# A change to a kernel

A Trainium2 kernel in raw Bass for eight cores. Each change is traced through the code before it is run; then its result is given, and at the end why.

## The inputs

From the reference program:

~~~python
kernel_name = 'mk_xattn_seq_d4_seqx_r8_eb9bf3'
~~~

The reference program's inputs, by name, type and shape, before any split over the cores:

~~~text
x: float32 [8, 100, 256]
ctx_1024: float32 [8, 1444, 128]
pos_1xS: int32 [1, 100]
mask_BxS2_bk0: bool [8, 1444]
mask_BxS_ik0: int32 [8, 100]
L0_xattn_ln_q_g: float32 [256]
L0_xattn_ln_q_b: float32 [256]
L0_xattn_Wq: float32 [256, 1024]
L0_xattn_Wkv: float32 [128, 2048]
L0_xattn_Wo: float32 [1024, 256]
L0_xattn_attn_gate: float32 [1]
L0_xattn_ln_ff_g: float32 [256]
L0_xattn_ln_ff_b: float32 [256]
L0_xattn_W1: float32 [256, 1024]
L0_xattn_W2: float32 [1024, 256]
L0_xattn_ff_gate: float32 [1]
L1_xattn_ln_in_w: float32 [256]
L1_xattn_ln_post_attn_w: float32 [256]
L1_xattn_ln_post_cross_w: float32 [256]
L1_xattn_v_qkv: float32 [256, 768]
L1_xattn_l_qkv: float32 [256, 768]
L1_xattn_v_dense: float32 [256, 256]
L1_xattn_l_dense: float32 [256, 256]
L1_xattn_cq_w: float32 [256, 128]
L1_xattn_ckv_w: float32 [128, 256]
L1_xattn_cdense_w: float32 [128, 256]
L1_xattn_v_gate: float32 [256, 688]
L1_xattn_v_up: float32 [256, 688]
L1_xattn_v_down: float32 [688, 256]
L1_xattn_l_gate: float32 [256, 688]
L1_xattn_l_up: float32 [256, 688]
L1_xattn_l_down: float32 [688, 256]
L2_xattn_W_mem: float32 [256, 128]
L2_xattn_W_gate: float32 [256, 512]
L2_xattn_b_gate: float32 [256]
L2_xattn_norm_w: float32 [256]
L3_xattn_W_mem: float32 [256, 128]
L3_xattn_W_gate: float32 [256, 512]
L3_xattn_b_gate: float32 [256]
L3_xattn_norm_w: float32 [256]
~~~

## The kernel

This version passes the check below. Parts that the changes do not touch are left out, as marked.

~~~python
import numpy as np
import concourse.bass as bass
from concourse import mybir
from contextlib import ExitStack
FP32 = mybir.dt.float32
FP32R = mybir.dt.float32r
U8 = mybir.dt.uint8
I32 = mybir.dt.int32
ALU = mybir.AluOpType
ACT = mybir.ActivationFunctionType
AX = mybir.AxisListType
CORES = 8
P = 128
S, D = 100, 256
C = D // P
SK, DM = 1444, 128
HEADS = 16
DH0 = 64
F0 = HEADS * DH0
M0 = F0 // P
HD1, CHD1 = 16, 8
FF1 = 688
FC1 = -(-FF1 // P)
BIG = 3.0e38
CAUSAL = 1.0e30
FMAX = 3.4e38
CHUNKS, FULL = 12, 10
TAIL = (SK - FULL * P) // 2
assert FULL * P + 2 * TAIL == SK
PIECES = [(0, 512), (512, 1024), (1024, SK)]
NP = len(PIECES)
def chunk_rows(c):
    return P if c < FULL else TAIL
def chunk_start(c):
    return c * P if c < FULL else FULL * P + (c - FULL) * TAIL
BLOCKS = [(P, 0, 4), (P, 4, 8), (P, 8, FULL), (TAIL, FULL, CHUNKS)]
UNITS0 = [[P] * 4, [P] * 3, [P] * 3, [P, P, HEADS * S - 12 * P]]
QUADS = 4
ROUNDS = HEADS // QUADS
HQ = P // QUADS
EARLY = (3, 2, 9)
RING = 3
FILL0 = (-1, -1, -1, 0, 1, 3, 5, 6, 7)
TILES1 = ROUNDS * CHUNKS
CVW = 2 * HQ - 2 * CHD1
# ... lines 46 to 49 left out
REST_SLOT = 2 * QUADS - 1
MAX_ROW = 3 * CHD1
# ... lines 52 to 56 left out
QP = 4
GU = [[0, 1, 2], [3, 4], [5]]
VEC = {n: k for k, n in enumerate(
    ["ln_q_g", "ln_q_b", "ln_ff_g", "ln_ff_b", "ln_in", "ln_cross", "ln_post", "n2", "n3", "b2", "b3"])}
SIGNS = 2 * len(VEC)
NVEC = SIGNS + 3 + ROUNDS
VAR_BANK = [1, 1, 1, 1, 7, 4, 4]
TOKEN_COL = {2: 0, 5: 1}
def build_layers(nc, ins, out):
    ctx = ExitStack()
    with ctx:
        def sb(name, shape, dt=FP32):
            return ctx.enter_context(nc.sbuf_tensor(name, shape, dt))
        def sem(name):
            return ctx.enter_context(nc.semaphore(name))
        x = sb("x", [P, C, S])
        xc = sb("xc", [P, C, S])
        xn = sb("xn", [P, C, S])
        xe = sb("xe", [P, 2, C, S])
        rstd = sb("rstd", [P, S])
        mean0 = sb("mean0", [P, S])
        wo_mean = sb("wo_mean", [P, M0])
        rtok = sb("rtok", [P, 2])
        lm = sb("lm", [P, S])
        vm = sb("vm", [P, S])
        cossin = sb("cossin", [P, 2, S])
        vec = sb("vec", [P, NVEC])
        ident = sb("ident", [P, P])
        avg = sb("avg", [P, P])
# ... lines 86 to 88 left out
        eps5 = sb("eps5", [P, 1])
        eps6 = sb("eps6", [P, 1])
        warm = sb("warm", [P, 16])
        tgate = sb("tgate", [P, 2])
        negmin3 = sb("negmin3", [P, 8, NP])
        negmax = sb("negmax", [P, 8])
        den = sb("den", [P, 8])
        den3 = sb("den3", [P, NP])
        rdn = sb("rdn", [P, 8])
        rec16 = sb("rec16", [P, 2, HEADS])
        diag = sb("diag", [P, 4, P])
        rbc = sb("rbc", [P, 512])
        big8 = sb("big8", [P, M0, S])
        rawT = sb("rawT", [P, SK])
# ... lines 103 to 105 left out
        bias = sb("bias", [P, SK])
        qr = sb("qr", [P, 2, HEADS * S], FP32R)
        pt = sb("pt", [P, RING, 2, 512], FP32R)
        ptm = sb("ptm", [P, RING * QUADS * S])
# ... lines 110 to 118 left out
        wmemT = sb("wmemT", [P, 2, D])
        wgate = sb("wgate", [P, 2, 4, D])
        ps = ctx.enter_context(nc.psum_tensor("ps", [P, 8, 512], FP32))
# ... lines 122 to 174 left out
        probs = wide[0:S, 1, :]
        qm = flat[:, 0:S]
        oT = flat[:, 100:200]
        gate = flat[:, 400:600].rearrange("p (c t) -> p c t", c=C)
        fused = flat[:, 600:800].rearrange("p (c t) -> p c t", c=C)
        def vcol(name, c):
            return vec[:, 2 * VEC[name] + c:2 * VEC[name] + c + 1]
        token_of = vec[0:S, SIGNS:SIGNS + 1]
        q_lo_rows, q_sign = (vec[:, SIGNS + n:SIGNS + n + 1] for n in range(1, 3))
        def round_rows(r):
            return vec[:, SIGNS + 3 + r:SIGNS + 4 + r]
# ... lines 186 to 189 left out
        mean_mm, centred, squared, var_mm = sem("mean_mm"), sem("centred"), sem("squared"), sem("var_mm")
        std_ok, norm_step, norm_ok = sem("std_ok"), sem("norm_step"), sem("norm_ok")
        tok_std, tok_ok, gfold = sem("tok_std"), sem("tok_ok"), sem("gfold")
        gates_ok, q0_odd, pos_ok, cossin_mm, cossin_ok, vm_ok = (
            sem(n) for n in ("gates_ok", "q0_odd", "pos_ok", "cossin_mm", "cossin_ok", "vm_ok"))
        DENSE = ["q0", "o0", "f1", "f2", "qk", "rt", "vt", "d1", "cq", "cd", "gu", "dn",
                 "qm2", "qm3", "mc2", "mc3", "g2", "g3"]
        mm = {n: sem(f"{n}_mm") for n in DENSE}
        ev = {n: sem(f"{n}_ev") for n in DENSE if n not in ("o0", "rt", "cq", "gu", "mc2", "mc3")}
        xe_l = sem("xe_l")
        ATT = ["q_mm", "q_hi", "q_lo", "t_hi", "t_lo", "n_hi", "n_lo", "bias", "s_mm", "s_neg", "nmax", "p_exp", "rden",
# ... lines 201 to 205 left out
        rope, kbd_ok, kbd_p, sa_s, sa_x, sa_den, sa_e, sa_t, sa_pt, sa_pv, sa_rec, sa_rb = (
            sem(n) for n in ("rope", "kbd_ok", "kbd_p", "sa_s", "sa_x", "sa_den", "sa_e", "sa_t", "sa_pt", "sa_pv",
                             "sa_rec", "sa_rb"))
        wo_sums = sem("wo_sums")
        sa_made, fold_mm, fold_ok = sem("sa_made"), sem("fold_mm"), sem("fold_ok")
        gu_silu, gu_h, gu_v = sem("gu_silu"), sem("gu_h"), sem("gu_v")
        AM = {l: {n: sem(f"a{l}_{n}") for n in ["s_mm", "nmax", "p_exp", "rden", "t_mm", "pt_a", "pt_v",
                                                "pv_mm", "rb_mm", "rb_sb", "o_ev"]} for l in (2, 3)}
        fuse = sem("fuse")
        stored = sem("stored")
        def wait(eng, s, n):
            if n > 0:
                eng.wait_ge(s, n)
        def unit_index(g, u):
            return sum(len(x_) for x_ in UNITS0[:g]) + u
        def unit_col(g, u):
            return P * unit_index(g, u)
        def slot0(g, u):
            return 4 * (g % 2) + u
        def plan0(k):
            if k == 0:
                pieces = [(1, u, j) for u in range(len(UNITS0[1])) for j in range(NP)]
                return list(zip(FILL0, pieces))
            if k == len(UNITS0) - 1:
                return []
            pieces = [(k + 1, u, j) for u in range(len(UNITS0[k + 1])) for j in range(NP)]
            n = len(pieces)
            return [(m * 8 // n, it) for m, it in enumerate(pieces)]
        EXPS = [4, 8, 9, 10]
        EXP_LAG = 1
        C0_STEP = 6
        RDEN0, RB0, COSSIN = 1, 8, 4
        def piece1(n):
            return *ROWS1[n // NP], n % NP
        def slot1(n):
            r, u = ROWS1[n // NP]
            return REST_SLOT if r is None else QUADS * (r % 2) + u
        def bank1(t):
            return 3 + t % RING if t < WIDE1 else (3 + t - WIDE1) % (2 * RING)
        STEPS1 = TILES1 // STEP1
        def pieces_by(t):
            return min(PIECES1, AHEAD1 + t + 1 + min(1, max(t, 0) // 4))
        def pieces1(t):
            return range(pieces_by(t - 1), pieces_by(t))
        NEG_STEP = {}
# ... lines 251 to 255 left out
        def _(sp):
            def ld(dst, src, s):
                sp.dma_start(dst, src).then_inc(load[s], 16)
# ... lines 259 to 293 left out
            def stack(r, n, part):
                for g in range(QUADS):
                    row, of = HQ * g + n * CHD1, HQ * g + r * CHD1
                    ld(kst[row:row + CHD1, r, :].bitcast(FP32), part[of:of + CHD1, :].bitcast(FP32), f"kst{r}")
            sp.wait_ge(k_one, 1)
            sp.wait_ge(k_hi, NP)
            stack(0, 0, khi)
            stack(0, 2, khi)
            sp.wait_ge(k_fin, NP)
            stack(0, 1, klo)
            for r in range(1, ROUNDS):
# ... lines 305 to 312 left out
            for e in range(2):
                ld(wdown[:, e, 0:FC1 - 1, :],
                   ins["down"][e, 0:(FC1 - 1) * P, :].rearrange("(c p) n -> p c n", p=P), "down")
                ld(wdown[0:FF1 % P, e, FC1 - 1, :], ins["down"][e, (FC1 - 1) * P:FF1, :], "down")
            sp.wait_ge(norm_ok, 2 * 4)
            sp.dma_start(out, x[:, :, :]).then_inc(stored, 16)
            sp.wait_ge(stored, 16)
        @block.tensor
        def _(pe):
            def mean():
                pe.wait_ge(load["x"], 16)
                pe.wait_ge(consts, 1)
                for c in range(C):
                    last = pe.matmul(ps[:, 0, 0:S], avg[:, :], x[:, c, :], start=c == 0, stop=c == C - 1)
                last.then_inc(mean_mm, 1)
            def var(n):
                pe.wait_ge(squared, n + 1)
                for c in range(C):
                    last = pe.matmul(ps[:, VAR_BANK[n], 0:S], avg[:, :], xn[:, c, :], start=c == 0, stop=c == C - 1)
                if n in TOKEN_COL:
                    for c in range(C):
                        last = pe.matmul(ps[0:S, VAR_BANK[n], P:P + 1], xn[:, c, :], avg[:, 0:1],
                                         start=c == 0, stop=c == C - 1)
                last.then_inc(var_mm, 1)
            def dense(dst, ops):
                for n, (w, v) in enumerate(ops):
                    last = pe.matmul(dst, w, v, start=n == 0, stop=n == len(ops) - 1)
                return last
            def k_piece(j):
                k0, k1 = PIECES[j]
                if j == 0:
                    pe.wait_ge(load["l1att"], 64)
                    pe.wait_ge(A0["s_neg"], NP * 13)
                pe.matmul(ps[:, j, 0:k1 - k0], wck[:, :], rawT[:, k0:k1], start=True, stop=True).then_inc(k_mm, 1)
            def cv_tile(t):
                if t == 2:
                    pe.wait_ge(fold_ok, 1)
                for c in range(4 * t, 4 * t + 4):
                    last = pe.matmul(ps[0:chunk_rows(c), 6 + t % 2, (c % 4) * DM:(c % 4 + 1) * DM],
                                     rawT[:, chunk_start(c):chunk_start(c) + chunk_rows(c)], wcv[:, :],
                                     start=True, stop=True)
                last.then_inc(cv_mm, 1)
            def keep_warm(n, bank):
                for _ in range(n):
                    pe.matmul(ps[:, bank, :], qlo[:, 0:P], qlo[:, 0:512], start=True, stop=True)
            def start_clock(n):
                for _ in range(n):
                    pe.matmul(ps[:, 7, 0:P], avg[:, :], ones[:, :], start=True, stop=True)
# ... lines 361 to 365 left out
            start_clock(EARLY[2])
            pe.wait_ge(norm_ok, 2)
            pe.wait_ge(load["wq"], 16)
            for m in range(M0):
# ... lines 370 to 374 left out
            for xq in range(QP):
                if xq % 2 == 0:
                    pe.wait_ge(ev["q0"], xq // 2 + 1)
                    pe.wait_ge(q0_odd, xq // 2 + 1)
                for i in range(2):
# ... lines 380 to 397 left out
            def t0_tile(k, c):
                tt = k * CHUNKS + c
                if c == 0:
                    pe.wait_ge(a["p_exp"], unit_index(k, len(UNITS0[k]) - 1) + 1)
                wait(pe, a["pt_lo"], tt - RING + 1)
                for u in range(len(UNITS0[k])):
                    last = pe.transpose(ps[0:chunk_rows(c), 3 + tt % RING, u * P:(u + 1) * P],
                                        wide[:, slot0(k, u), chunk_start(c):chunk_start(c) + chunk_rows(c)],
                                        ident[:, :])
                last.then_inc(a["t_mm"], 1)
            def pv0_tile(k, c):
                tt, kr, w = k * CHUNKS + c, chunk_rows(c), sum(UNITS0[k])
                for n, block_ in enumerate(BLOCKS):
                    if k == 0 and c == block_[1]:
                        pe.wait_ge(a["n_lo"], n + 1)
                if c == 0:
                    wait(pe, a["o_ev"], k)
                pe.wait_ge(a["pt_lo"], tt + 1)
                for i, (lh, rh) in enumerate([(nhi, pthi), (nhi, ptlo), (nlo, pthi)]):
                    last = pe.matmul(ps[:, 6, 0:w], lh[0:kr, c, :], rh[0:kr, tt % RING, 0:w],
                                     start=c == 0 and i == 0, stop=c == CHUNKS - 1 and i == 2)
                last.then_inc(a["pv_mm"], 1)
            def rb0(k):
                s = slot0(k, 0)
                pe.wait_ge(a["rden"], k + 1)
                wait(pe, a["rb_sb"], k)
                if k == 0:
                    pe.wait_ge(cossin_ok, 1)
                for u, rows in enumerate(UNITS0[k]):
                    last = pe.transpose(ps[:, 7, u * P:u * P + rows],
                                        rdn[0:rows, s + u:s + u + 1].to_broadcast([rows, P]), ident[0:rows, 0:rows])
                last.then_inc(a["rb_mm"], 1)
            def c0_heads(ns):
                for h in ns:
                    r, p_ = DH0 * (h % 2), h // 2
                    last = pe.matmul(ps[r:r + DH0, p_ // 4, (p_ % 4) * S:(p_ % 4 + 1) * S],
                                     wv0[:, h * DH0:(h + 1) * DH0], outT[:, h * S:(h + 1) * S], start=True, stop=True)
                return last
# ... lines 436 to 466 left out
            def o0_rows(first, end):
                for m in range(C):
                    for p_ in range(first, end):
                        last = pe.matmul(ps[:, 4 + m, 0:S], wo[:, p_, m * P:(m + 1) * P], big8[:, p_, :],
                                         start=p_ == 0, stop=p_ == M0 - 1)
                return last
# ... lines 473 to 503 left out
            def experts(w, c0, c1):
                return [(w[:, e, c, c0:c1], xe[:, e, c, :]) for e in range(2) for c in range(C)]
# ... lines 506 to 593 left out
            def neg1_rows(first, count):
                for i in range(count):
                    last = pe.transpose(ps[0:HQ, 7, i * P:(i + 1) * P], negs[:, first + i, :], ident[:, :])
                last.then_inc(b["neg_t"], 1)
            def neg1(r):
                pe.wait_ge(b["nmax"], 1 if r == 0 else r + 2)
                if r == 0:
                    pe.wait_ge(fold_ok, 2)
                neg1_rows(0 if r == 0 else FULL1 + 2 + (r - 1) * FULL1, FULL1 + 1 if r == 0 else FULL1)
            def neg1_rest():
                pe.wait_ge(b["nmax"], 2)
                neg1_rows(FULL1 + 1, 1)
# ... lines 606 to 631 left out
            def den1(r):
                pe.wait_ge(b["pv_cp"], r + 1)
                pe.matmul(ps[:, 7, 0:S], densel[:, r, :], csum[:, r, :], start=r == 0, stop=r == ROUNDS - 1)\
                  .then_inc(b["den_mm"], 1)
# ... lines 636 to 672 left out
            def gu_batch(i):
                for g in range(2):
                    for m in GU[i]:
                        rows = min(P, FF1 - m * P)
                        k = (m - GU[i][0]) * S
                        last = dense(ps[0:rows, 2 * i + g, k:k + S],
                                     [(wgu[:, g, e, c, m * P:m * P + rows], xe[:, e, c, :])
                                      for e in range(2) for c in range(C)])
                    last.then_inc(mm["gu"], 1)
            def down_batch(i):
                pe.wait_ge(gu_v, i + 1)
                for c in GU[i]:
                    rows = min(P, FF1 - c * P)
                    for m in range(C):
                        for e in range(2):
                            last = pe.matmul(ps[:, 6 + m, 0:S], wdown[0:rows, e, c, m * P:(m + 1) * P],
                                             hexp[0:rows, e, c, :], start=c == 0 and e == 0,
                                             stop=c == FC1 - 1 and e == 1)
                return last
# ... lines 692 to 697 left out
            for l in (2, 3):
                a_ = AM[l]
                if l == 2:
                    pe.wait_ge(fold_ok, 2)
                    pe.wait_ge(ev["dn"], 1)
                else:
                    keep_warm(4, 6)
                    pe.wait_ge(gfold, 2 * C + 1)
                    pe.wait_ge(fuse, 2)
                src = x if l == 2 else fused
                dense(ps[:, 3, 0:S], [(wmem[:, l - 2, c, :], src[:, c, :]) for c in range(C)]).then_inc(mm[f"qm{l}"], 1)
                def gate_x(m):
                    for n in range(C):
                        pe.matmul(ps[:, 5 + 2 * m, 0:S], wgate[:, l - 2, n, m * P:(m + 1) * P], x[:, n, :],
                                  start=n == 0, stop=False)
                if l == 2:
                    gate_x(0)
                else:
                    var(5)
                pe.wait_ge(ev[f"qm{l}"], 1)
                for j, (k0, k1) in enumerate(PIECES):
                    pe.matmul(ps[0:S, j, 0:k1 - k0], qm, rawT[:, k0:k1], start=True, stop=True).then_inc(a_["s_mm"], 1)
                if l == 3:
                    pe.wait_ge(norm_ok, 2 * 3)
                    gate_x(0)
                gate_x(1)
                def transposes(j):
                    pe.wait_ge(a_["p_exp"], j + 1)
                    for c in range(4 * j, 4 * j + 4):
                        kr, ks = chunk_rows(c), chunk_start(c)
                        bank = 3 + j if j < 2 else 2 if c < FULL else 1
                        last = pe.transpose(ps[0:kr, bank, (c % 4) * S:(c % 4 + 1) * S], probs[:, ks:ks + kr],
                                            ident[0:S, 0:S])
                    last.then_inc(a_["t_mm"], 1)
                def pv(c0, c1):
                    for c in range(c0, c1):
                        kr = chunk_rows(c)
                        last = pe.matmul(ps[:, 6, 0:S], rawn[0:kr, c, :], ptm[0:kr, c * S:(c + 1) * S],
                                         start=c == 0, stop=c == CHUNKS - 1)
                    return last
                keep_warm(4, 6)
                transposes(0)
                keep_warm(1, 6)
                transposes(1)
                pe.wait_ge(a_["pt_v"], 1)
                pv(0, 4)
                transposes(2)
                pe.wait_ge(a_["pt_v"], 2)
                pv(4, 8)
                pe.wait_ge(a_["rden"], 1)
                pe.transpose(ps[:, 0, 0:S], rdn[0:S, 0:1].to_broadcast([S, P]), ident[0:S, 0:S]).then_inc(a_["rb_mm"], 1)
                pe.wait_ge(a_["pt_a"], 1)
                pe.wait_ge(a_["pt_v"], 3)
                pv(8, CHUNKS).then_inc(a_["pv_mm"], 1)
                keep_warm(2, 3)
                pe.wait_ge(a_["o_ev"], 1)
                for m in range(C):
                    pe.matmul(ps[:, 5 + 2 * m, 0:S], wgate[:, l - 2, 2, m * P:(m + 1) * P], oT, start=False, stop=True)\
                      .then_inc(mm[f"g{l}"], 1)
                for c in range(C):
                    last = pe.matmul(ps[:, 1, c * S:(c + 1) * S], wmemT[:, l - 2, c * P:(c + 1) * P], oT,
                                     start=True, stop=True)
                last.then_inc(mm[f"mc{l}"], 1)
            var(6)
        @block.scalar
        def _(act):
            tables = [0]
            def table(func):
                act.activation(warm[:, tables[0]:tables[0] + 1], eps5[:, 0:1], func)
                tables[0] += 1
            def norm(n, then, centre=False, token=None):
                if centre:
                    act.wait_ge(centred, n + 1)
                    src = xc
                else:
                    if n == 2:
                        act.wait_ge(ev["f2"], 1)
                    elif n == 3:
                        act.wait_ge(ev["d1"], 1)
                    elif n == 4:
                        act.wait_ge(ev["cd"], 1)
                    src = x
                if n < 5:
                    act.activation(xn[:, :, :], src[:, :, :], ACT.Square).then_inc(squared, 1)
                act.wait_ge(var_mm, n + 1)
                act.activation(rstd[:, :], ps[:, VAR_BANK[n], 0:S], ACT.Sqrt, bias=(eps5 if centre else eps6)[:, 0:1])\
                   .then_inc(std_ok, 1)
                if token is not None:
                    act.activation(rtok[0:S, token:token + 1], ps[0:S, VAR_BANK[n], P:P + 1], ACT.Sqrt,
                                   bias=eps6[0:S, 0:1]).then_inc(tok_std, 1)
                if then is not None:
                    table(then)
            def k_hi_piece(j):
                k0, k1 = PIECES[j]
                act.wait_ge(k_mm, j + 1)
                act.activation(khi[:, k0:k1], ps[:, j, 0:k1 - k0], ACT.Copy).then_inc(k_hi, 1)
            def cv_out(t):
                act.wait_ge(cv_mm, t + 1)
                if t == 0:
                    act.wait_ge(A1["made"], 1)
                n = HQ // 2
                for k, (rows, c0, c1) in enumerate([(P, 0, 4)] if t < 2 else [(P, 0, 2), (TAIL, 2, 4)]):
                    bank = ps[0:rows, 6 + t % 2, :].rearrange("p (c g s d) -> p c g s d", c=4, g=QUADS, s=2)
                    for side in range(2):
                        last = act.activation(cvx[0:rows, 4 * t + c0:4 * t + c1, :, side * HQ:side * HQ + n],
                                              bank[:, c0:c1, :, side, :], ACT.Copy)
                    last.then_inc(cv_ok, 1)
# ... lines 805 to 809 left out
            for half in range(2):
                act.wait_ge(mm["q0"], half + 1)
                act.activation(qbd[0:DH0, 4 * half:4 * half + 4, 0, :],
                               ps[0:DH0, 2 + half, 0:4 * S].rearrange("p (m t) -> p m t", m=4), ACT.Copy, scale=DH0 ** -0.5)\
                   .then_inc(ev["q0"], 1)
            def t0_hi(j):
                k0, k1 = PIECES[j]
                act.activation(thi[:, k0:k1], rawT[:, k0:k1], ACT.Copy).then_inc(a["t_hi"], 1)
            def q0_hi(xq):
                act.wait_ge(a["q_mm"], xq + 1)
                act.activation(qhi[:, 4 * S * xq:4 * S * (xq + 1)], ps[:, 4 + xq, 0:4 * S], ACT.Copy).then_inc(a["q_hi"], 1)
            act.wait_ge(load["ctxT"], 16)
            t0_hi(0)
# ... lines 823 to 827 left out
            def p0_exp(g, u):
                s, m = slot0(g, u), UNITS0[g][u]
                act.wait_ge(a["nmax"], unit_index(g, u) + 1)
                act.activation(wide[0:m, s, :], wide[0:m, s, :], ACT.Exp, bias=negmax[0:m, s:s + 1], scale=-1.0,
                               accum_out=den[0:m, s:s + 1]).then_inc(a["p_exp"], 1)
            def pt0_hi(k, c):
                tt, kr, w = k * CHUNKS + c, chunk_rows(c), sum(UNITS0[k])
                wait(act, a["pv_mm"], tt - RING + 1)
                act.wait_ge(a["t_mm"], tt + 1)
                act.activation(pthi[0:kr, tt % RING, 0:w], ps[0:kr, 3 + tt % RING, 0:w], ACT.Copy).then_inc(a["pt_hi"], 1)
            def rb0_out(k):
                w = sum(UNITS0[k])
                wait(act, a["o_ev"], k)
                act.wait_ge(a["rb_mm"], k + 1)
                act.activation(rbc[:, 0:w], ps[:, 7, 0:w], ACT.Copy).then_inc(a["rb_sb"], 1)
            def c0_out(n, first, end):
                act.wait_ge(a["c_mm"], n)
                act.activation(big8[:, first:end, :], ps[:, first // 4, first % 4 * S:(first % 4 + end - first) * S]
                               .rearrange("p (m t) -> p m t", t=S), ACT.Copy).then_inc(a["c_ev"], 1)
# ... lines 847 to 904 left out
            for n in range(4):
# ... lines 906 to 909 left out
                for h in range(4):
                    act.activation(sself[:, n, h * S:(h + 1) * S], ps[0:S, n, h * S:(h + 1) * S], ACT.Exp,
                                   bias=rec16[0:S, 0, 4 * n + h:4 * n + h + 1]).then_inc(sa_e, 1)
            for n in range(4):
                act.wait_ge(sa_t, n + 1)
                act.activation(ptself[:, n, :], ps[0:S, n, 0:4 * S], ACT.Copy).then_inc(sa_pt, 1)
            table(ACT.Sqrt)
            norm(3, ACT.Exp)
            cv_out(2)
            b = A1
            def p1_exp(t):
                kr = chunk_rows(t % CHUNKS)
                wait(act, b["pv_mm"], t - RING1 + 1)
                act.wait_ge(b["st_mm"], t + 1)
                act.activation(pt32[0:kr, t % RING1, 0:QUADS * S], ps[0:kr, bank1(t), 0:QUADS * S], ACT.Exp)\
                   .then_inc(b["p_exp"], 1)
            def pv1_out(r):
                act.wait_ge(b["pv_mm"], CHUNKS * (r + 1))
                act.activation(csum[:, r, :], ps[:, 6, 0:S], ACT.Copy).then_inc(b["pv_cp"], 1)
            for p_ in range(STEPS1 + 1):
                if p_ < STEPS1:
# ... lines 931 to 942 left out
            for l in (2, 3):
                a_ = AM[l]
                if l == 3:
                    table(ACT.Sqrt)
                act.wait_ge(mm[f"qm{l}"], 1)
                act.activation(qm, ps[:, 3, 0:S], ACT.Copy, scale=D ** -0.5).then_inc(ev[f"qm{l}"], 1)
                if l == 3:
                    norm(5, ACT.Exp, token=1)
                act.wait_ge(a_["nmax"], 1)
                for j, (k0, k1) in enumerate(PIECES):
                    act.activation(probs[:, k0:k1], ps[0:S, j, 0:k1 - k0], ACT.Exp, bias=negmax[0:S, 0:1],
                                   scale=1.0 if l == 2 else rtok[0:S, 1:2],
                                   accum_out=den3[0:S, j:j + 1]).then_inc(a_["p_exp"], 1)
                act.wait_ge(a_["t_mm"], 3)
                act.activation(ptm[:, 8 * S:10 * S], ps[:, 2, 0:2 * S], ACT.Copy).then_inc(a_["pt_a"], 1)
                act.wait_ge(a_["rb_mm"], 1)
                act.activation(rbc[:, 0:S], ps[:, 0, 0:S], ACT.Copy).then_inc(a_["rb_sb"], 1)
                table(ACT.Sigmoid)
                for m in range(C):
                    act.wait_ge(mm[f"g{l}"], m + 1)
                    act.activation(gate[:, m, :], ps[:, 5 + 2 * m, 0:S], ACT.Sigmoid, bias=vcol(f"b{l}", m))\
                       .then_inc(ev[f"g{l}"], 1)
            table(ACT.Sqrt)
            norm(6, None)
        @block.vector
        def _(dve):
            steps = [0]
            def chain(ins_):
                steps[0] += 1
                ins_.then_inc(norm_step, 1)
                dve.wait_ge(norm_step, steps[0])
            def both(ap):
                return ap.unsqueeze(1).to_broadcast([P, C, S])
            def centre(n):
                dve.wait_ge(mean_mm, n + 1)
                dve.tensor_tensor(xc[:, :, :], x[:, :, :], both(ps[:, 0, 0:S]), ALU.subtract).then_inc(centred, 1)
            def norm(n, g, bvec=None, src=x, dst=xn):
                dve.wait_ge(std_ok, n + 1)
                chain(dve.reciprocal(rstd[:, :], rstd[:, :]))
                if bvec is not None:
                    for c in range(C):
                        last = dve.scalar_tensor_tensor(xn[:, c, :], src[:, c, :], vcol(g, c), rstd[:, :],
                                                        ALU.mult, ALU.mult)
                    chain(last)
                    for c in range(C):
                        dve.tensor_scalar(xn[:, c, :], xn[:, c, :], vcol(bvec, c), None, ALU.add).then_inc(norm_ok, 1)
                    return
                for c in range(C):
                    dve.scalar_tensor_tensor(dst[:, c, :], src[:, c, :], vcol(g, c), rstd[:, :], ALU.mult, ALU.mult)\
                       .then_inc(norm_ok, 1)
            def operands(name, g):
                dve.wait_ge(ev[name], 1)
                dve.wait_ge(vm_ok, 3)
                for e, m in enumerate((vm, lm)):
                    for c in range(C):
                        last = dve.scalar_tensor_tensor(xe[:, e, c, :], x[:, c, :], vcol(g, c), m[:, :], ALU.mult, ALU.mult)
                last.then_inc(xe_l, 1)
            def deviations(n):
                dve.wait_ge(std_ok, n + 1)
                chain(dve.reciprocal(rstd[:, :], rstd[:, :]))
            def token_deviations(k):
                dve.wait_ge(tok_std, k + 1)
                dve.reciprocal(rtok[0:S, k:k + 1], rtok[0:S, k:k + 1]).then_inc(tok_ok, 1)
            def residual(name, bank, gcol=None):
                dve.wait_ge(mm[name], 1)
                if gcol is None:
                    dve.tensor_tensor(x[:, :, :], ps[:, bank:bank + 2, 0:S], x[:, :, :], ALU.add).then_inc(ev[name], 1)
                else:
                    dve.scalar_tensor_tensor(x[:, :, :], ps[:, bank:bank + 2, 0:S], tgate[:, gcol:gcol + 1], x[:, :, :],
                                             ALU.mult, ALU.add).then_inc(ev[name], 1)
            def k_lo_piece(j):
                k0, k1 = PIECES[j]
                dve.wait_ge(k_hi, j + 1)
                dve.tensor_tensor(klo[:, k0:k1], ps[:, j, 0:k1 - k0], khi[:, k0:k1].bitcast(FP32), ALU.subtract)\
                   .then_inc(k_fin, 1)
# ... lines 1018 to 1028 left out
            def t0_lo(j):
                k0, k1 = PIECES[j]
                dve.wait_ge(a["t_hi"], j + 1)
                dve.tensor_tensor(tlo[:, k0:k1], rawT[:, k0:k1], thi[:, k0:k1].bitcast(FP32), ALU.subtract)\
                   .then_inc(a["t_lo"], 1)
            def q0_lo(xq):
                c0, c1 = 4 * S * xq, 4 * S * (xq + 1)
                dve.wait_ge(a["q_hi"], xq + 1)
                dve.tensor_tensor(qlo[:, c0:c1], ps[:, 4 + xq, 0:4 * S], qhi[:, c0:c1].bitcast(FP32), ALU.subtract)\
                   .then_inc(a["q_lo"], 1)
# ... lines 1039 to 1057 left out
                    dve.tensor_reduce(negmax[0:m, s:s + 1], negmin3[0:m, s, :], AX.X, ALU.min).then_inc(a["nmax"], 1)
            def r0den(g):
                s, e = slot0(g, 0), slot0(g, 0) + len(UNITS0[g])
                dve.wait_ge(a["p_exp"], unit_index(g, len(UNITS0[g]) - 1) + 1)
                wait(dve, a["rb_mm"], g)
                last_rows = UNITS0[g][-1]
                if last_rows < P:
                    dve.reciprocal(rdn[:, s:e - 1], den[:, s:e - 1])
                    dve.reciprocal(rdn[0:last_rows, e - 1:e], den[0:last_rows, e - 1:e]).then_inc(a["rden"], 1)
                else:
                    dve.reciprocal(rdn[:, s:e], den[:, s:e]).then_inc(a["rden"], 1)
            def pt0_lo(k, c):
                tt, kr, w = k * CHUNKS + c, chunk_rows(c), sum(UNITS0[k])
                dve.wait_ge(a["pt_hi"], tt + 1)
                dve.tensor_tensor(ptlo[0:kr, tt % RING, 0:w], ps[0:kr, 3 + tt % RING, 0:w],
                                  pthi[0:kr, tt % RING, 0:w].bitcast(FP32), ALU.subtract).then_inc(a["pt_lo"], 1)
            def o0_ev(k):
                w, c0 = sum(UNITS0[k]), unit_col(k, 0)
                dve.wait_ge(a["pv_mm"], (k + 1) * CHUNKS)
                dve.wait_ge(a["rb_sb"], k + 1)
                dve.tensor_tensor(outT[:, c0:c0 + w], ps[:, 6, 0:w], rbc[:, 0:w], ALU.mult).then_inc(a["o_ev"], 1)
# ... lines 1079 to 1186 left out
            def neg1_out(r):
                dve.wait_ge(b["neg_t"], 1 if r == 0 else r + 2)
                w = QUADS * S if r == 0 else FULL1 * P
                dve.tensor_tensor(qf[0:HQ, r, 0:w], ps[0:HQ, 7, 0:w], qf[0:HQ, r, 0:w].bitcast(FP32), ALU.add)\
                   .then_inc(b["q_z"], 1)
            def neg1_rest_out():
                dve.wait_ge(b["neg_t"], 2)
                rest = ps[0:HQ, 7, 0:HQ * (ROUNDS - 1)].rearrange("p (r c) -> p r c", c=HQ)[:, :, 0:REST1]
                dve.tensor_tensor(qf[0:HQ, 1:ROUNDS, FULL1 * P:QUADS * S], rest,
                                  qf[0:HQ, 1:ROUNDS, FULL1 * P:QUADS * S].bitcast(FP32), ALU.add).then_inc(b["q_z"], 1)
            def u1(r):
                dve.wait_ge(b["pv_cp"], r + 1)
                if r == 0:
                    dve.tensor_scalar(cT, csum[:, r, :], round_rows(r), None, ALU.mult).then_inc(b["u_ok"], 1)
                else:
                    dve.wait_ge(b["u_ok"], r)
                    dve.scalar_tensor_tensor(cT, csum[:, r, :], round_rows(r), cT, ALU.mult, ALU.add).then_inc(b["u_ok"], 1)
# ... lines 1204 to 1229 left out
            for i, ms in enumerate(GU):
                rows, m0, m1 = min(P, FF1 - ms[0] * P), ms[0], ms[-1] + 1
                def tokens(ap):
                    return ap[0:rows].unsqueeze(1).to_broadcast([rows, len(ms), S])
                def bank(g):
                    return ps[0:rows, 2 * i + g, 0:len(ms) * S].rearrange("p (m t) -> p m t", t=S)
                dve.wait_ge(mm["gu"], 2 * i + 1)
                dve.tensor_tensor(gsilu[0:rows, m0:m1, :], bank(0), tokens(rstd[:, :]), ALU.mult).then_inc(gu_h, 1)
                dve.wait_ge(mm["gu"], 2 * i + 2)
                for e, re in enumerate((rv, rl)):
# ... lines 1240 to 1243 left out
                    last = dve.tensor_tensor(hexp[0:rows, e, m0:m1, :], hexp[0:rows, e, m0:m1, :],
                                             gsilu[0:rows, m0:m1, :], ALU.mult)
                last.then_inc(gu_v, 1)
            residual("dn", 6)
            for l in (2, 3):
                a_ = AM[l]
                for j, (k0, k1) in enumerate(PIECES):
                    dve.wait_ge(a_["s_mm"], j + 1)
                    last = dve.tensor_reduce(negmin3[0:S, 0, j:j + 1], ps[0:S, j, 0:k1 - k0], AX.X, ALU.max)
                chain(last)
                if l == 2:
                    dve.tensor_reduce(negmax[0:S, 0:1], negmin3[0:S, 0, :], AX.X, ALU.max, negate=True).then_inc(a_["nmax"], 1)
                else:
                    chain(dve.tensor_reduce(negmax[0:S, 1:2], negmin3[0:S, 0, :], AX.X, ALU.max, negate=True))
                    dve.wait_ge(tok_ok, 2)
                    dve.tensor_tensor(negmax[0:S, 0:1], negmax[0:S, 1:2], rtok[0:S, 1:2], ALU.mult).then_inc(a_["nmax"], 1)
                for j in range(2):
                    dve.wait_ge(a_["t_mm"], j + 1)
                    dve.tensor_copy(ptm[:, 4 * j * S:4 * (j + 1) * S], ps[:, 3 + j, 0:4 * S]).then_inc(a_["pt_v"], 1)
                dve.wait_ge(a_["p_exp"], NP)
                chain(dve.tensor_reduce(den[0:S, 0:1], den3[0:S, :], AX.X, ALU.add))
                dve.reciprocal(rdn[0:S, 0:1], den[0:S, 0:1]).then_inc(a_["rden"], 1)
                dve.wait_ge(a_["t_mm"], 3)
                dve.tensor_copy(ptm[0:TAIL, 10 * S:12 * S], ps[0:TAIL, 1, 2 * S:4 * S]).then_inc(a_["pt_v"], 1)
                dve.wait_ge(a_["rb_sb"], 1)
                dve.wait_ge(a_["pv_mm"], 1)
                dve.tensor_tensor(oT, ps[:, 6, 0:S], rbc[:, 0:S], ALU.mult).then_inc(a_["o_ev"], 1)
                dve.wait_ge(ev[f"g{l}"], 2)
                dve.wait_ge(mm[f"mc{l}"], 1)
                mc = ps[:, 1, 0:2 * S].rearrange("p (c t) -> p c t", c=C)
                dve.tensor_tensor(gate[:, :, :], mc, gate[:, :, :], ALU.mult).then_inc(fuse, 1)
                dve.wait_ge(fuse, 2 * (l - 2) + 1)
                dve.tensor_tensor(fused[:, :, :], x[:, :, :], gate[:, :, :], ALU.add).then_inc(fuse, 1)
                dve.wait_ge(fuse, 2 * (l - 2) + 2)
                dve.tensor_tensor(xn[:, :, :], fused[:, :, :], fused[:, :, :], ALU.mult).then_inc(squared, 1)
                norm(l + 3, f"n{l}", src=fused, dst=x)
                if l == 2:
                    token_deviations(1)
        @block.gpsimd
        def _(pool):
            pool.memset(avg[:, :], 1.0 / D)
            pool.memset(eps5[:, :], 1e-5)
            pool.memset(eps6[:, :], 1e-6).then_inc(consts, 1)
            pool.memset(ones[:, :], 1.0)
            pool.memset(vm[:, :], 0.0).then_inc(consts, 1)
# ... lines 1289 to 1292 left out
            pool.wait_ge(load["mask"], 32)
            pool.tensor_scalar(bias[:, :], mask_u8, BIG, -BIG, ALU.mult, ALU.add).then_inc(a["bias"], 1)
            pool.wait_ge(load["ctx"], 32)
            for n, (rows, c0, c1) in enumerate(BLOCKS):
                pool.tensor_copy(nhi[0:rows, c0:c1, :], rawn[0:rows, c0:c1, :]).then_inc(a["n_hi"], 1)
                pool.wait_ge(a["n_hi"], n + 1)
                pool.tensor_tensor(nlo[0:rows, c0:c1, :], rawn[0:rows, c0:c1, :], nhi[0:rows, c0:c1, :].bitcast(FP32),
# ... lines 1300 to 1304 left out
            pool.wait_ge(pos_ok, 2)
            pool.tensor_tensor(pos_f, pos_f, pos_neg, ALU.add).then_inc(pos_ok, 1)
            pool.wait_ge(pos_ok, 3)
            pool.tensor_scalar(pos_f, pos_f, 0.0, float(S - 1), ALU.max, ALU.min).then_inc(pos_ok, 1)
            pool.wait_ge(pos_ok, 4)
            pool.wait_ge(load["consts"], 16)
            pool.tensor_scalar(onehot, pos_f[0:S, :], token_of, None, ALU.is_equal).then_inc(pos_ok, 1)
            pool.tensor_scalar(tt_one, tt_i, 1.0, None, ALU.is_equal).then_inc(vm_ok, 1)
            pool.wait_ge(vm_ok, 1)
            pool.tensor_tensor(vm[:, 0:S - 1], tt_one[:, 0:S - 1], tt_one[:, 1:S], ALU.mult).then_inc(vm_ok, 1)
            pool.wait_ge(vm_ok, 2)
            pool.tensor_scalar(lm[:, :], vm[:, :], -1.0, 1.0, ALU.mult, ALU.add).then_inc(vm_ok, 1)
            pool.wait_ge(load["l1att"], 64)
            for c in range(C):
# ... lines 1319 to 1358 left out
                pool.tensor_scalar(wmem[:, 1, c, :], wmem[:, 1, c, :], vcol("n2", c), None, ALU.mult).then_inc(gfold, 1)
    return nc
def _columns(v):
    return v.reshape(C, P).T
def _chunks(w):
    return w.reshape(-1, P, w.shape[1]).transpose(1, 0, 2)
def _stacked(w):
    s = np.zeros((w.shape[0], ROUNDS, QUADS, HQ), w.dtype)
    heads = w.reshape(w.shape[0], QUADS, ROUNDS, CHD1).transpose(0, 2, 1, 3)
    for n in range(3):
        s[:, :, :, n * CHD1:(n + 1) * CHD1] = heads
    return s.reshape(w.shape[0], ROUNDS, P)
# ... lines 1371 to 1383 left out
        ident=np.eye(P, dtype=f), rot=rot, postab=np.concatenate([np.cos(ang), np.sin(ang) * sign], 1).astype(f),
# ... lines 1385 to 1387 left out
def kernel(**inputs):
# ... lines 1389 to 1413 left out
        wmemT=np.stack([g[f"L{n}_xattn_W_mem"].T for n in (2, 3)]),
# ... lines 1415 to 1418 left out
    for core in range(CORES):
# ... lines 1420 to 1423 left out
    aps = {n[3:]: nc.dram_tensor(n, v.shape, mybir.dt.from_np(v.dtype), kind="ExternalInput").ap()
           for n, v in maps[0].items()}
    out = nc.dram_tensor("out_xT", (P, C, S), FP32, kind="ExternalOutput").ap()
# ... lines 1427 to 1430 left out
~~~

## The check

Each version is built for the chip and then run in the instruction-level simulator with its race detector on. The run must end, and the outputs must be finite and agree with the reference within bounds. A version can fail by a data race, a semaphore race, a deadlock, NaN or inf, wrong values, a read of memory that it has not written, or a refusal by the build. The simulator fills memory that was never written with NaN and refuses most reads of bytes that still belong to an earlier tile. The race detector takes semaphore waits and drains, with what follows from them, as order. Queue order serves between TensorE's matmuls and transposes, except in the row-tile case below; on another engine it does not order a compute instruction's write after an earlier compute instruction's read, whatever the distance. It also counts as data races, when nothing orders them, two engines on one PSUM bank and 32-partition quadrant, reads included; two matmuls from different row tiles of one tiling mode into one bank and quadrant; and two Pool instructions in which different Q7 cores both read or both write the same 16 partitions, the cores being counted from each operand's start partition. A wait on an engine's compute instruction covers its earlier compute instructions. Most reads of SBUF or PSUM bytes last written under another tensor's name are refused, padding included.

## Change 1, to the kernel above

~~~diff
--- before.py
+++ after.py
@@ -61,7 +61,8 @@
 SIGNS = 2 * len(VEC)
 NVEC = SIGNS + 3 + ROUNDS
 VAR_BANK = [1, 1, 1, 1, 7, 4, 4]
-TOKEN_COL = {2: 0, 5: 1}
+TOKEN_COL = {2: 0, 5: 1, 6: 2}
+PARTS = [(0, 2, 0), (2, 4, 0), (4, 8, 1), (8, 12, 2)]
 def build_layers(nc, ins, out):
     ctx = ExitStack()
     with ctx:
@@ -76,7 +77,7 @@
         rstd = sb("rstd", [P, S])
         mean0 = sb("mean0", [P, S])
         wo_mean = sb("wo_mean", [P, M0])
-        rtok = sb("rtok", [P, 2])
+        rtok = sb("rtok", [P, 3])
         lm = sb("lm", [P, S])
         vm = sb("vm", [P, S])
         cossin = sb("cossin", [P, 2, S])
@@ -93,7 +94,7 @@
         negmin3 = sb("negmin3", [P, 8, NP])
         negmax = sb("negmax", [P, 8])
         den = sb("den", [P, 8])
-        den3 = sb("den3", [P, NP])
+        den3 = sb("den3", [P, len(PARTS)])
         rdn = sb("rdn", [P, 8])
         rec16 = sb("rec16", [P, 2, HEADS])
         diag = sb("diag", [P, 4, P])
@@ -209,9 +210,9 @@
         wo_sums = sem("wo_sums")
         sa_made, fold_mm, fold_ok = sem("sa_made"), sem("fold_mm"), sem("fold_ok")
         gu_silu, gu_h, gu_v = sem("gu_silu"), sem("gu_h"), sem("gu_v")
-        AM = {l: {n: sem(f"a{l}_{n}") for n in ["s_mm", "nmax", "p_exp", "rden", "t_mm", "pt_a", "pt_v",
+        AM = {l: {n: sem(f"a{l}_{n}") for n in ["s_mm", "nmax", "p_exp", "rden", "t_mm", "pt_v",
                                                 "pv_mm", "rb_mm", "rb_sb", "o_ev"]} for l in (2, 3)}
-        fuse = sem("fuse")
+        fuse, spread_mm = sem("fuse"), sem("spread_mm")
         stored = sem("stored")
         def wait(eng, s, n):
             if n > 0:
@@ -330,10 +331,21 @@
                 for c in range(C):
                     last = pe.matmul(ps[:, VAR_BANK[n], 0:S], avg[:, :], xn[:, c, :], start=c == 0, stop=c == C - 1)
                 if n in TOKEN_COL:
-                    for c in range(C):
-                        last = pe.matmul(ps[0:S, VAR_BANK[n], P:P + 1], xn[:, c, :], avg[:, 0:1],
-                                         start=c == 0, stop=c == C - 1)
+                    last = token_sums(n)
                 last.then_inc(var_mm, 1)
+            def token_sums(n):
+                for c in range(C):
+                    last = pe.matmul(ps[0:S, VAR_BANK[n], P:P + 1], xn[:, c, :], avg[:, 0:1],
+                                     start=c == 0, stop=c == C - 1)
+                return last
+            def token_var(n):
+                pe.wait_ge(squared, n + 1)
+                token_sums(n).then_inc(var_mm, 1)
+            def token_spread(n):
+                k = TOKEN_COL[n]
+                pe.wait_ge(tok_ok, k + 1)
+                pe.transpose(ps[:, VAR_BANK[n], 0:S], rtok[0:S, k:k + 1].to_broadcast([S, P]), ident[0:S, 0:S])\
+                  .then_inc(spread_mm, 1)
             def dense(dst, ops):
                 for n, (w, v) in enumerate(ops):
                     last = pe.matmul(dst, w, v, start=n == 0, stop=n == len(ops) - 1)
@@ -703,7 +715,7 @@
                 else:
                     keep_warm(4, 6)
                     pe.wait_ge(gfold, 2 * C + 1)
-                    pe.wait_ge(fuse, 2)
+                    pe.wait_ge(fuse, 2 * C)
                 src = x if l == 2 else fused
                 dense(ps[:, 3, 0:S], [(wmem[:, l - 2, c, :], src[:, c, :]) for c in range(C)]).then_inc(mm[f"qm{l}"], 1)
                 def gate_x(m):
@@ -713,52 +725,56 @@
                 if l == 2:
                     gate_x(0)
                 else:
-                    var(5)
+                    token_var(5)
                 pe.wait_ge(ev[f"qm{l}"], 1)
                 for j, (k0, k1) in enumerate(PIECES):
                     pe.matmul(ps[0:S, j, 0:k1 - k0], qm, rawT[:, k0:k1], start=True, stop=True).then_inc(a_["s_mm"], 1)
+                    if l == 3 and j == 0:
+                        token_spread(5)
                 if l == 3:
                     pe.wait_ge(norm_ok, 2 * 3)
                     gate_x(0)
                 gate_x(1)
-                def transposes(j):
-                    pe.wait_ge(a_["p_exp"], j + 1)
-                    for c in range(4 * j, 4 * j + 4):
-                        kr, ks = chunk_rows(c), chunk_start(c)
-                        bank = 3 + j if j < 2 else 2 if c < FULL else 1
-                        last = pe.transpose(ps[0:kr, bank, (c % 4) * S:(c % 4 + 1) * S], probs[:, ks:ks + kr],
-                                            ident[0:S, 0:S])
+                def transposes(n):
+                    c0, c1, _ = PARTS[n]
+                    pe.wait_ge(a_["p_exp"], n + 1)
+                    wait(pe, a_["pt_v"], n - 1)
+                    for c in range(c0, c1):
+                        kr, ks, k = chunk_rows(c), chunk_start(c), (c - c0) * S
+                        bank = 3 + n % 2
+                        if c >= FULL:
+                            bank, k = 2, (c - FULL) * S
+                        last = pe.transpose(ps[0:kr, bank, k:k + S], probs[:, ks:ks + kr], ident[0:S, 0:S])
                     last.then_inc(a_["t_mm"], 1)
-                def pv(c0, c1):
+                def pv(n):
+                    c0, c1, _ = PARTS[n]
+                    pe.wait_ge(a_["pt_v"], n + 1 if n < 3 else 5)
                     for c in range(c0, c1):
                         kr = chunk_rows(c)
                         last = pe.matmul(ps[:, 6, 0:S], rawn[0:kr, c, :], ptm[0:kr, c * S:(c + 1) * S],
                                          start=c == 0, stop=c == CHUNKS - 1)
                     return last
-                keep_warm(4, 6)
+                keep_warm(2, 6)
                 transposes(0)
-                keep_warm(1, 6)
                 transposes(1)
-                pe.wait_ge(a_["pt_v"], 1)
-                pv(0, 4)
+                pv(0)
                 transposes(2)
-                pe.wait_ge(a_["pt_v"], 2)
-                pv(4, 8)
+                pv(1)
+                transposes(3)
+                pv(2)
                 pe.wait_ge(a_["rden"], 1)
                 pe.transpose(ps[:, 0, 0:S], rdn[0:S, 0:1].to_broadcast([S, P]), ident[0:S, 0:S]).then_inc(a_["rb_mm"], 1)
-                pe.wait_ge(a_["pt_a"], 1)
-                pe.wait_ge(a_["pt_v"], 3)
-                pv(8, CHUNKS).then_inc(a_["pv_mm"], 1)
+                pv(3).then_inc(a_["pv_mm"], 1)
                 keep_warm(2, 3)
                 pe.wait_ge(a_["o_ev"], 1)
                 for m in range(C):
                     pe.matmul(ps[:, 5 + 2 * m, 0:S], wgate[:, l - 2, 2, m * P:(m + 1) * P], oT, start=False, stop=True)\
                       .then_inc(mm[f"g{l}"], 1)
                 for c in range(C):
-                    last = pe.matmul(ps[:, 1, c * S:(c + 1) * S], wmemT[:, l - 2, c * P:(c + 1) * P], oT,
-                                     start=True, stop=True)
-                last.then_inc(mm[f"mc{l}"], 1)
-            var(6)
+                    pe.matmul(ps[:, 1, c * S:(c + 1) * S], wmemT[:, l - 2, c * P:(c + 1) * P], oT,
+                              start=True, stop=True).then_inc(mm[f"mc{l}"], 1)
+            token_var(6)
+            token_spread(6)
         @block.scalar
         def _(act):
             tables = [0]
@@ -780,8 +796,9 @@
                 if n < 5:
                     act.activation(xn[:, :, :], src[:, :, :], ACT.Square).then_inc(squared, 1)
                 act.wait_ge(var_mm, n + 1)
-                act.activation(rstd[:, :], ps[:, VAR_BANK[n], 0:S], ACT.Sqrt, bias=(eps5 if centre else eps6)[:, 0:1])\
-                   .then_inc(std_ok, 1)
+                if n < 5:
+                    act.activation(rstd[:, :], ps[:, VAR_BANK[n], 0:S], ACT.Sqrt, bias=(eps5 if centre else eps6)[:, 0:1])\
+                       .then_inc(std_ok, 1)
                 if token is not None:
                     act.activation(rtok[0:S, token:token + 1], ps[0:S, VAR_BANK[n], P:P + 1], ACT.Sqrt,
                                    bias=eps6[0:S, 0:1]).then_inc(tok_std, 1)
@@ -949,21 +966,20 @@
                 if l == 3:
                     norm(5, ACT.Exp, token=1)
                 act.wait_ge(a_["nmax"], 1)
-                for j, (k0, k1) in enumerate(PIECES):
-                    act.activation(probs[:, k0:k1], ps[0:S, j, 0:k1 - k0], ACT.Exp, bias=negmax[0:S, 0:1],
+                for n, (c0, c1, j) in enumerate(PARTS):
+                    k0, k1, at = chunk_start(c0), min(SK, chunk_start(c1 - 1) + P), PIECES[j][0]
+                    act.activation(probs[:, k0:k1], ps[0:S, j, k0 - at:k1 - at], ACT.Exp, bias=negmax[0:S, 0:1],
                                    scale=1.0 if l == 2 else rtok[0:S, 1:2],
-                                   accum_out=den3[0:S, j:j + 1]).then_inc(a_["p_exp"], 1)
-                act.wait_ge(a_["t_mm"], 3)
-                act.activation(ptm[:, 8 * S:10 * S], ps[:, 2, 0:2 * S], ACT.Copy).then_inc(a_["pt_a"], 1)
+                                   accum_out=den3[0:S, n:n + 1]).then_inc(a_["p_exp"], 1)
+                table(ACT.Sigmoid)
                 act.wait_ge(a_["rb_mm"], 1)
                 act.activation(rbc[:, 0:S], ps[:, 0, 0:S], ACT.Copy).then_inc(a_["rb_sb"], 1)
-                table(ACT.Sigmoid)
                 for m in range(C):
                     act.wait_ge(mm[f"g{l}"], m + 1)
                     act.activation(gate[:, m, :], ps[:, 5 + 2 * m, 0:S], ACT.Sigmoid, bias=vcol(f"b{l}", m))\
                        .then_inc(ev[f"g{l}"], 1)
             table(ACT.Sqrt)
-            norm(6, None)
+            norm(6, None, token=2)
         @block.vector
         def _(dve):
             steps = [0]
@@ -1003,6 +1019,12 @@
             def token_deviations(k):
                 dve.wait_ge(tok_std, k + 1)
                 dve.reciprocal(rtok[0:S, k:k + 1], rtok[0:S, k:k + 1]).then_inc(tok_ok, 1)
+            def token_norm(n, g):
+                k = TOKEN_COL[n]
+                dve.wait_ge(spread_mm, k)
+                for c in range(C):
+                    dve.scalar_tensor_tensor(x[:, c, :], fused[:, c, :], vcol(g, c), ps[:, VAR_BANK[n], 0:S], ALU.mult,
+                                             ALU.mult).then_inc(norm_ok, 1)
             def residual(name, bank, gcol=None):
                 dve.wait_ge(mm[name], 1)
                 if gcol is None:
@@ -1247,9 +1269,13 @@
             residual("dn", 6)
             for l in (2, 3):
                 a_ = AM[l]
+                if l == 3:
+                    token_deviations(1)
                 for j, (k0, k1) in enumerate(PIECES):
                     dve.wait_ge(a_["s_mm"], j + 1)
                     last = dve.tensor_reduce(negmin3[0:S, 0, j:j + 1], ps[0:S, j, 0:k1 - k0], AX.X, ALU.max)
+                    if l == 3 and j == 0:
+                        token_norm(5, "n2")
                 chain(last)
                 if l == 2:
                     dve.tensor_reduce(negmax[0:S, 0:1], negmin3[0:S, 0, :], AX.X, ALU.max, negate=True).then_inc(a_["nmax"], 1)
@@ -1257,28 +1283,33 @@
                     chain(dve.tensor_reduce(negmax[0:S, 1:2], negmin3[0:S, 0, :], AX.X, ALU.max, negate=True))
                     dve.wait_ge(tok_ok, 2)
                     dve.tensor_tensor(negmax[0:S, 0:1], negmax[0:S, 1:2], rtok[0:S, 1:2], ALU.mult).then_inc(a_["nmax"], 1)
-                for j in range(2):
-                    dve.wait_ge(a_["t_mm"], j + 1)
-                    dve.tensor_copy(ptm[:, 4 * j * S:4 * (j + 1) * S], ps[:, 3 + j, 0:4 * S]).then_inc(a_["pt_v"], 1)
-                dve.wait_ge(a_["p_exp"], NP)
+                for n in range(3):
+                    c0, c1, _ = PARTS[n]
+                    dve.wait_ge(a_["t_mm"], n + 1)
+                    dve.tensor_copy(ptm[:, c0 * S:c1 * S], ps[:, 3 + n % 2, 0:(c1 - c0) * S]).then_inc(a_["pt_v"], 1)
+                dve.wait_ge(a_["p_exp"], len(PARTS))
                 chain(dve.tensor_reduce(den[0:S, 0:1], den3[0:S, :], AX.X, ALU.add))
                 dve.reciprocal(rdn[0:S, 0:1], den[0:S, 0:1]).then_inc(a_["rden"], 1)
-                dve.wait_ge(a_["t_mm"], 3)
-                dve.tensor_copy(ptm[0:TAIL, 10 * S:12 * S], ps[0:TAIL, 1, 2 * S:4 * S]).then_inc(a_["pt_v"], 1)
+                dve.wait_ge(a_["t_mm"], 4)
+                dve.tensor_copy(ptm[:, 8 * S:FULL * S], ps[:, 4, 0:(FULL - 8) * S]).then_inc(a_["pt_v"], 1)
+                dve.tensor_copy(ptm[0:TAIL, FULL * S:CHUNKS * S], ps[0:TAIL, 2, 0:(CHUNKS - FULL) * S]).then_inc(a_["pt_v"], 1)
                 dve.wait_ge(a_["rb_sb"], 1)
                 dve.wait_ge(a_["pv_mm"], 1)
                 dve.tensor_tensor(oT, ps[:, 6, 0:S], rbc[:, 0:S], ALU.mult).then_inc(a_["o_ev"], 1)
-                dve.wait_ge(ev[f"g{l}"], 2)
-                dve.wait_ge(mm[f"mc{l}"], 1)
-                mc = ps[:, 1, 0:2 * S].rearrange("p (c t) -> p c t", c=C)
-                dve.tensor_tensor(gate[:, :, :], mc, gate[:, :, :], ALU.mult).then_inc(fuse, 1)
-                dve.wait_ge(fuse, 2 * (l - 2) + 1)
-                dve.tensor_tensor(fused[:, :, :], x[:, :, :], gate[:, :, :], ALU.add).then_inc(fuse, 1)
-                dve.wait_ge(fuse, 2 * (l - 2) + 2)
-                dve.tensor_tensor(xn[:, :, :], fused[:, :, :], fused[:, :, :], ALU.mult).then_inc(squared, 1)
-                norm(l + 3, f"n{l}", src=fused, dst=x)
-                if l == 2:
-                    token_deviations(1)
+                step = 2 * C * (l - 2)
+                for c in range(C):
+                    dve.wait_ge(ev[f"g{l}"], c + 1)
+                    dve.wait_ge(mm[f"mc{l}"], c + 1)
+                    dve.tensor_tensor(gate[:, c, :], ps[:, 1, c * S:(c + 1) * S], gate[:, c, :], ALU.mult).then_inc(fuse, 1)
+                for c in range(C):
+                    dve.wait_ge(fuse, step + c + 1)
+                    dve.tensor_tensor(fused[:, c, :], x[:, c, :], gate[:, c, :], ALU.add).then_inc(fuse, 1)
+                for c in range(C):
+                    dve.wait_ge(fuse, step + C + c + 1)
+                    last = dve.tensor_tensor(xn[:, c, :], fused[:, c, :], fused[:, c, :], ALU.mult)
+                last.then_inc(squared, 1)
+            token_deviations(2)
+            token_norm(6, "n3")
         @block.gpsimd
         def _(pool):
             pool.memset(avg[:, :], 1.0 / D)
~~~

### Trace

1. Inventory, in the diff's order.
- `TOKEN_COL` gains `6: 2`. `PARTS` splits 12 chunks as 2+2+4+4 over PIECES 0, 0, 1, 2.
- `rtok` has 3 columns, `den3` has 4.
- Semaphore `pt_a` goes for each layer and `spread_mm` is new.
- PE gains `token_sums`, `token_var` and `token_spread` (bank 4, `tok_ok`, `spread_mm`).
- PE's `fuse` wait becomes `2 * C` = 4. `var(5)`/`var(6)` become token-only.
- Transposes alternate banks 3 and 4, with the tail in bank 2. `pv(n)` waits on `pt_v`.
- `mm[mc{l}]` is now incremented once per c, both into bank 1.
- ACT skips the `rstd` Sqrt for n >= 5 and runs four Exps. Its `ptm` copy goes, the Sigmoid table moves, and `norm(6)` takes token 2.
- DVE gains `token_norm`, takes over every `ptm` copy, and does the gate, fused and square steps per c.

2. Exp ranges. n=0: `k0`=0, `k1`=chunk_start(1)+128=256, bank 0 columns 0:256. n=1: 256:512, bank 0. n=2: 512:1024, bank 1 columns 0:512. n=3: chunk_start(11)=1280+82=1362, plus 128 is 1490, cut to 1444; bank 2 columns 0:420. All of `probs` is covered and `den3` columns 0 to 3 are all written before the reduce, which waits `p_exp >= 4`.

3. Transposes and slots. n=0: chunks 0,1 in bank 3, no `pt_v` wait. n=1: chunks 2,3 in bank 4, wait count 0. n=2: four chunks in bank 3 after `pt_v >= 1`, which is the copy of part 0 out of bank 3. n=3: chunks 8,9 in bank 4 after `pt_v >= 2`, the copy of part 1; chunks 10,11 in bank 2 at columns 0 and 100. Does bank 2 still have readers? `p_exp >= 4` covers the Exp of bank 2, and the Exps wait `nmax`, which follows DVE's reduce. Closed.

4. Could this interlock? DVE copy n needs `t_mm` n+1. PE's `pv(0)` needs `pt_v` 1, `pv(1)` needs 2, `pv(2)` needs 3. DVE reaches 3 after `t_mm` 3, then computes `rden` after `p_exp` 4, then waits `t_mm >= 4`, which PE issued before `pv(2)`. PE waits `rden`, transposes into bank 0, then `pv(3)` waits `pt_v >= 5`; DVE makes increments 4 and 5 without needing `rb_mm`. No cycle. `ptm` for chunks 8,9 has 128 rows, for 10,11 it has 82, equal to the `kr` read.

5. Banks 0, 3 and 6. The `rdn` transpose into bank 0 follows `rden`, hence all Exps. `keep_warm(2, 3)` follows `pt_v >= 5`, so DVE has finished with bank 3. The next layer's bank 6 warmups follow `o_ev`. These hold.

6. Layer 3 token path. DVE squares give `squared` 6 (five from ACT before). PE `token_var(5)` waits 6 and raises `var_mm` to 6; ACT writes `rtok[:, 1]`, `tok_std` 2; DVE `token_deviations(1)` gives `tok_ok` 2. PE issues score piece 0, then `token_spread(5)` waits `tok_ok >= 2` and writes bank 4, `spread_mm` 1. DVE reduces piece 0 and `token_norm(5)` waits `spread_mm >= 1`, giving `norm_ok` 6, which PE awaits before `gate_x(0)`. DVE does `token_deviations(1)` before its `s_mm` wait, so there is no loop. Bank 4: ACT's Sqrt read is ordered by `tok_std`, and DVE's read by `norm_ok` before `transposes(1)`.

7. Final norm: `squared` 7, `var_mm` 7, `tok_std` 3, `tok_ok` 3, `spread_mm` 2, `norm_ok` 8, matching the sync engine's `2 * 4`. In `token_norm`, the one PSUM tensor input and the SBUF pointer scalar are legal. The value 1/std per token, transposed across all partitions, replaces `rstd` correctly.

8. WAR on DVE. `token_norm(5)` writes `x`, read earlier by the fused add; the later `fuse` waits cover that add. `fused` is rewritten in layer 3 after `chain(last)`, where `last` is the piece 2 reduce, issued after `token_norm`. Closed. `fuse` counts: layer 2 ends at 4, layer 3 uses `step` = 4, and PE's wait of 4 means both fused columns are made.

9. The per-c `mc` increments. PE issues, with no wait in between:
`pe.matmul(ps[:, 1, c * S:(c + 1) * S], ...).then_inc(mm[f"mc{l}"], 1)` for c=0 (bank 1, columns 0:100) and c=1 (bank 1, columns 100:200), on all partitions.
DVE for c=0 waits `ev[g] >= 1` and `mm[mc] >= 1`, then reads `ps[:, 1, 0:S]`.
Question: is the c=1 matmul ordered before that read? `mc >= 1` is met by the c=0 matmul alone. `ev[g] >= 1` comes from ACT's Sigmoid of bank 5 after `mm[g] >= 1`, a matmul before both `mc` matmuls. DVE's other waits, `rb_sb` and `pv_mm`, are older still. Nothing makes PE's c=1 matmul wait for the DVE read either: its last wait was `o_ev`, made before the read.
So a TensorE write and a VectorE read of bank 1, all four quadrants, are unordered. The column ranges are disjoint, but the Trainium skill's PSUM page says a different address in the same bank and quadrant still collides and asks for guarding by bank × quadrant. The old code incremented only on the last matmul and DVE waited for it before any bank 1 read; that order is gone.

10. Is the same pattern present elsewhere? The gate matmuls use banks 5 and 7, so ACT reading 5 while PE writes 7 is separate. DVE's part copies in bank 3 or 4 run beside PE writes in the other bank. The second DVE multiply (c=1) waits `mc >= 2` and is clean. Only the c=0 read in step 9 is exposed, in layer 2 first.

11. Left out in whole or part: `_constants`, `kernel`, `pv1_tile`, `s0_neg`, `s0_piece`, `s1_max`, `s1_piece`, `st1_tile`; none touches bank 1 at this point of the program.

12. Weighing. The counts, slots, token path and ranges all balance, so no hang or wrong value is expected. The unordered pair in bank 1 exists whatever the actual timing, because the detector accepts only waits and drains, with what follows from them, as order between PE and DVE. The forecast is a data race, a PSUM bank conflict between the second `mc2` matmul and DVE's first gate multiply.

Verdict before the run: it fails with a data race (chance of passing: 4 in 100).

### Result

The version failed with a data race.

~~~text
PsumBankConflict: PSUM bank conflict (core 0): DVE READ(ps) and the earlier PE WRITE(ps) both use PSUM bank 1, partitions 0-31, and nothing orders them: the earlier instruction is PE instruction #1117 and engine DVE is only synchronized with PE instructions through #1116.
Prior Instruction I-1676 :  PE Matmult out=[dt.float32@ps_set+612:[[4096, 128], [1, 100]]] in=[dt.float32@wide_set+100:[[10108, 128], [1, 100]], dt.float32@wmemT_set+128:[[512, 128], [1, 128]]] start_tensor_calc=True stop_tensor_calc=True tile_size=(128, 128) tile_position=(0, 0)  update:S[mc2_mm]++1
Current Instruction I-2788 : DVE TensorTensor wait:S[mc2_mm]>=1 out=[dt.float32@wide_set+400:[[10108, 128], [1, 100]]] in=[dt.float32@ps_set+512:[[4096, 128], [1, 100]], dt.float32@wide_set+400:[[10108, 128], [1, 100]]] op=AluOpType.mult  update:S[fuse]++1
~~~

## Trying a fix

Step 9 found it. The earlier write I-1676 is the c=1 `mc2` matmul at `ps_set+612`, bank 1 column 100; the read I-2788 at `ps_set+512` waits `mc2_mm` >= 1, which covers PE only through #1116. A repair can separate the banks or wait for both; a second bank keeps the per-c hand-over.

~~~diff
--- before.py
+++ after.py
@@ -772,5 +772,5 @@
                       .then_inc(mm[f"g{l}"], 1)
                 for c in range(C):
-                    pe.matmul(ps[:, 1, c * S:(c + 1) * S], wmemT[:, l - 2, c * P:(c + 1) * P], oT,
+                    pe.matmul(ps[:, 1 + c, 0:S], wmemT[:, l - 2, c * P:(c + 1) * P], oT,
                               start=True, stop=True).then_inc(mm[f"mc{l}"], 1)
             token_var(6)
@@ -1301,5 +1301,5 @@
                     dve.wait_ge(ev[f"g{l}"], c + 1)
                     dve.wait_ge(mm[f"mc{l}"], c + 1)
-                    dve.tensor_tensor(gate[:, c, :], ps[:, 1, c * S:(c + 1) * S], gate[:, c, :], ALU.mult).then_inc(fuse, 1)
+                    dve.tensor_tensor(gate[:, c, :], ps[:, 1 + c, 0:S], gate[:, c, :], ALU.mult).then_inc(fuse, 1)
                 for c in range(C):
                     dve.wait_ge(fuse, step + c + 1)
~~~

The c=0 product stays in bank 1 and c=1 goes to bank 2, so the first multiply shares no bank with the second matmul. The risk is an older reader of bank 2: `pt_v` >= 5 covers the tail copy and `p_exp` >= 4 the Exp. Layer 3 rewrites bank 2 after `fuse` >= 4, which covers both multiplies. No count changes. A second fault hidden behind the first remains possible, but the recounted waits show none. Chance of passing: 91 in 100.

The patched version passed the check.

The pass confirms that the conflict is gone and that the check finds no second fault behind it; the patched version was not run on a chip. The patch cures the fault: the c=1 matmul may still run beside the c=0 multiply, now in another bank. No wait or count was added and no part of the change is given up. The two hunks belong together and were tested as a pair.

## Why change 1 failed

The rule that decides is one bank and quadrant, whatever the columns; it comes from the check's text and the message, and the Trainium skill's PSUM page agrees. Before the change, only the last of the two bank 1 matmuls incremented, and DVE waited for it before reading the product.

A chip can be harmed: that page measures such overlaps as `PSUM_COLLISION`, status 1004, with wrong data read. This kernel on a chip is not run.

The trace in hindsight. The forecast was right, and step 9 decided it.

One slip in step 9: "DVE waited for it before any bank 1 read". The old DVE had already reduced score piece 1 from bank 1 and copied `ps[0:TAIL, 1, 2 * S:4 * S]`; the wait preceded only the read of the `mc` product.

Step 11 rests on left-out lines: "none touches bank 1 at this point of the program" is a guess about unprinted code.

The recounts of ranges, `pt_v`, `norm_ok` and `spread_mm` in steps 2 to 8 hold. The patched version's pass settles, for the simulator, the doubts about interlock and the token path, which it keeps unchanged.

To carry over. When one completion increment over several matmuls is split into one per matmul so that VectorE or ScalarE can start earlier, check that each matmul which no wait orders before or after the read writes another PSUM bank or quadrant than the one being read; disjoint columns are not enough.
